# A change to a kernel

A Trainium2 kernel in raw Bass. Each change is traced through the code before it is run; then its result is given, and at the end why.

## The inputs

The reference program's inputs, by name, type and shape:

~~~text
L0_attn_x: float32 [2, 2048, 256]
L0_attn_rms_w: float32 [256]
L0_attn_Wf_w: float32 [256, 256]
L0_attn_Wf_b: float32 [256]
L0_attn_Wzg_w: float32 [256, 256]
L0_attn_Wz_w: float32 [256, 256]
L0_attn_Wga_w: float32 [256, 256]
L0_attn_Wgb_w: float32 [256, 256]
L0_attn_Wout_w: float32 [256, 256]
L0_attn_Wout_b: float32 [256]
L0_ffn_Wr: float32 [256, 4]
L0_ffn_br: float32 [4]
L0_ffn_Wg: float32 [4, 256, 1024]
L0_ffn_Wu: float32 [4, 256, 1024]
L0_ffn_Wd: float32 [4, 1024, 256]
L1_attn_W_in: float32 [1024, 256]
L1_attn_conv_w: float32 [512, 4]
L1_attn_conv_b: float32 [512]
L1_attn_W_x: float32 [160, 512]
L1_attn_W_dt: float32 [512, 128]
L1_attn_b_dt: float32 [512]
L1_attn_A_log: float32 [512, 16]
L1_attn_D: float32 [512]
L1_attn_W_out: float32 [256, 512]
L1_attn_b_out: float32 [256]
L1_ffn_weight: float32 [256, 256]
L1_ffn_bias: float32 [256]
~~~

## The kernel

This version passes the check below. Parts that the changes do not touch are left out, as marked.

~~~python
from contextlib import ExitStack
import concourse.bass as bass
from concourse import mybir
P = 128
B, T, D = 2, 2048, 256
KB = D // P
TILES = B * T // P
TPC = 4
CH = TPC * P
CPB = T // CH
CHUNKS = B * CPB
TPB = T // P
S0 = 256
SB = S0 // P
NE, FF = 4, 1024
FB = FF // P
# ... lines 17 to 22 stand in the diff
EPS = 1e-5
# ... lines 24 to 29 left out
U32 = mybir.dt.uint32
# ... lines 31 to 39 left out
def build(nc, a, out):
    with ExitStack() as ctx:
        def sem(name):
# ... lines 43 to 52 stand in the diff
        w_x = sb(ctx, "w_x", [P, DB, DR + SPLIT + DS])
# ... lines 54 to 61 left out
        dest_u = sb(ctx, "dest_u", [P, TILES], U32)
        top_w = sb(ctx, "top_w", [P, TILES])
        idx4 = sb(ctx, "idx4", [P, TPC], U32)
        neg_half = sb(ctx, "neg_half", [P, TILES])
        l0 = ExitStack()
        x_sb = sb(l0, "x_sb", [P, TILES, D])
# ... lines 68 to 73 left out
        bias_f = sb(l0, "bias_f", [PARTS, 3 * D + PARTS])
# ... lines 75 to 81 stand in the diff
        tmp0 = sb(l0, "tmp0", [P, 4, TILES])
        rstd0 = sb(l0, "rstd0", [P, TILES])
        rr0 = sb(l0, "rr0", [P, TILES])
        rt = sb(l0, "rt", [P, 8, TILES, NE])
# ... lines 86 to 92 stand in the diff
        z_sb = sb(l0, "z_sb", [P, SB, CH], BF16)
        og_sb = sb(l0, "og_sb", [P, SB, CH], BF16)
        h_sb = sb(l0, "h_sb", [P, SB, CH], BF16)
        gated = sb(l0, "gated", [P, SB, CH], BF16)
        carry0 = sb(l0, "carry0", [P, SB], BF16)
# ... lines 98 to 111 stand in the diff
        l0.close()
        l1 = ExitStack()
# ... lines 114 to 122 left out
        x1 = [sb(l1, f"x1_{b}", [P, TPC, D]) for b in range(B)]
        carry1 = [sb(l1, f"carry1_{b}", [P, DS, DB]) for b in range(B)]
        dbu = [sb(l1, f"dbu{i}", [P, DB, CH]) for i in range(2)]
        hst = [sb(l1, f"hst{i}", [P, DB, CH]) for i in range(STATE_BUFS)]
# ... lines 127 to 141 stand in the diff
        ld_small = sem("ld_small")
# ... lines 143 to 146 left out
        zero_set = sem("zero_set")
        pool_passed = sem("pool_passed")
        sp_passed = sem("sp_passed")
        zero_filled = sem("zero_filled")
# ... lines 151 to 174 left out
        mix_added = sem("mix_added")
# ... lines 176 to 182 stand in the diff
        silu_ready = sem("silu_ready")
        hid_ready = sem("hid_ready")
        hid_turned = sem("hid_turned")
# ... lines 186 to 207 stand in the diff
        soft_ready = sem("soft_ready")
# ... lines 209 to 227 left out
        out_ready = sem("out_ready")
# ... lines 229 to 234 left out
        def wait_past(eng, semaphore, value):
            if not isinstance(value, int) or value > 0:
                eng.wait_ge(semaphore, value)
        @block.sync
        def _(sp):
            half = TILES // 2
            for i in range(2):
                for q in range(4):
                    lo = i * half + q * half // 4
                    sp.dma_start(x_sb[:, lo:lo + half // 4, :], a["x"][:, lo:lo + half // 4, :]).then_inc(ld_x[i], 16)
            for t, name in ((cols0, "cols0"), (w_r, "w_r"), (tri, "tri"), (small, "small"), (bias_f, "bias_f"),
                            (ident, "ident")):
# ... lines 247 to 291 stand in the diff
                sp.dma_start(out[:, bass.ds(b * TPB + j * TPC, TPC), :], o_st[:]).then_inc(stored, 16)
            def store_c(q):
                sp.wait_ge(m_free, group(q - 1, G_BC) + 1)
                sp.sem_inc(sp_passed, 1)
                sp.dma_start(c_rows[bass.ds(q, 1), :, :], bc_rows[DS:2 * DS, :]).then_inc(c_stored, 16)
            def load_c(q, m):
                if m == 0:
                    sp.wait_ge(c_stored, 16 * q + 16)
                    sp.sem_inc(sp_passed, 1)
# ... lines 301 to 308 left out
            def scan(q, b, j, ahead, before):
                for m in range(DS // 2):
                    load_c(q, m)
                    if m == 0 and ahead is not None:
                        load_chunk(q + 1, 1 - b, ahead)
                    if m == 5 and before:
# ... lines 315 to 321 stand in the diff
            with sp.Fori(1, CPB - 1) as j:
# ... lines 323 to 326 left out
            store_chunk(CHUNKS - 1, 1, CPB - 1)
# ... lines 328 to 334 stand in the diff
            pool.wait_ge(set_done, 3)
            first, second = slice(0, TILES // 2), slice(TILES // 2, TILES)
            for k, (dst, src, part) in enumerate(((rstd0, 0, first), (rstd0, 0, second), (rr0, 1, slice(0, TILES)))):
# ... lines 338 to 344 stand in the diff
                for i in range(TPC):
                    pool.indirect_dma_start(
# ... lines 347 to 365 stand in the diff
# ... lines 366 to 370 left out
            def result(q, b, h):
                two = slice(2 * h, 2 * h + 2)
# ... lines 373 to 385 stand in the diff
                        gate_y(q - 1)
                    pool.wait_ge(carry_done, g + 1)
                    pool.wait_ge(c_loaded[n // 2 % 2], 64 * q + 16 * (n // 4 + 1))
                    h = hst[n % STATE_BUFS]
                    c = c_bc[:, n % STATE_BUFS, :].unsqueeze(1).broadcast_to([P, DB, CH])
                    pool.tensor_tensor(h[:], h[:], c, ALU.mult).then_inc(hc_ready, 1)
                    if n in (6, 7) and before:
# ... lines 393 to 410 stand in the diff
            def turn_normed(c, u):
                wait_past(act, logits_ready, c - 1)
                for k in range(KB):
                    act.wait_ge(xn_turned, KB * c + k + 1)
                    act.copy(normedT[u][:, k, :], bank[2 * u + k][:]).then_inc(xnT_ready, 1)
# ... lines 416 to 427 left out
            def mixer(c, ahead):
                for s in range(SB):
# ... lines 430 to 435 left out
                    act.activation(sg_z[:, s, :], bank[2 + PROJ_ZG][:], ACT.Sigmoid).then_inc(sig_ready, 1)
                    act.wait_ge(proj_ready, r + PROJ_GA + 1)
# ... lines 438 to 444 stand in the diff
                mixer(c, True)
            mixer(CHUNKS - 1, False)
            def turn_in(j):
                act.wait_ge(xg_turned, j + 1)
                act.copy(xgT, bank[0][:, 0:D]).then_inc(xgT_ready, 1)
            def gate(j, half):
                act.wait_ge(up_ready, 2 * j + half + 1)
                act.activation(silu_g[:, half, :], bank[1 + 2 * half][:], ACT.Silu).then_inc(silu_ready, 1)
            def turn_hidden(j, half):
                act.wait_ge(hid_turned, 2 * j + half + 1)
                act.copy(hidT[:, half * FB // 2:(half + 1) * FB // 2, :], bank[5 + half][:]).then_inc(hidT_ready, 1)
            act.wait_ge(ld_w1, 16 * 7)
# ... lines 457 to 462 stand in the diff
            act.wait_ge(bw_turned, 1)
# ... lines 464 to 477 stand in the diff
            act.wait_ge(layer0_done, 5)
# ... lines 479 to 490 stand in the diff
                    act.activation(g_silu[:], g_silu[:], ACT.Silu).then_inc(gates_ready, 1)
# ... lines 492 to 494 left out
            def x_half(t, d):
                M = take(t, G_X + d)
                act.wait_ge(v_pre, PRE_STEPS * (t + 1) + PRE_HALO)
                act.copy(xpad[:, d, KC - 1:], M[:]).then_inc(m_free, 1)
# ... lines 499 to 563 left out
            def scan(q, b, j, before):
                ahead = j is not None
                for n in range(DS):
                    g = DS * q + n
                    for d in range(DB):
                        u = DB * g + d
                        if n == 0 and d == 0:
                            act.wait_ge(delta_ready, q + 1)
                        act.wait_ge(scan_done, u + 1)
                        act.activation(dA[:, d, :], delta[b][:, d, :], ACT.Exp,
                                       scale=negA[:, d, n:n + 1]).then_inc(dA_ready, 1)
                        if d == 1:
# ... lines 576 to 583 stand in the diff
            scan(1, 1, 1, True)
            with act.Fori(1, CPB - 1) as j:
                for b in range(B):
# ... lines 587 to 593 stand in the diff
        def _(v):
            steps = [0]
            def then(ins):
                steps[0] += 1
                ins.then_inc(v0, 1)
                v.wait_ge(v0, steps[0])
            def statistics(i):
# ... lines 601 to 617 left out
                v.tensor_scalar(tmp0[:, 0, part], var, EPS, None, ALU.add).then_inc(stats_ready, 1)
            def normed_tiles(c, u):
# ... lines 620 to 626 stand in the diff
# ... lines 627 to 668 left out
            def per_expert(x):
# ... lines 670 to 676 stand in the diff
                                 per_expert(br), ALU.add))
            then(v.tensor_reduce(rs[:, 0, :], logits, AX_X, ALU.max))
            v.tensor_tensor(shift, logits, per_tile(rs[:, 0, :]), ALU.subtract).then_inc(shifted, 1)
# ... lines 680 to 703 left out
            then(v.scalar_tensor_tensor(cum, per_expert(start), float(P), cum, ALU.mult, ALU.add))
# ... lines 705 to 710 stand in the diff
                                 start[0:1, 1:NE].unsqueeze(1).broadcast_to([1, n_slot, NE - 1]), ALU.is_ge))
            then(v.tensor_reduce(eidf[:, :, NE - 1], ef, AX_X, ALU.add))
            v.tensor_copy(eid[:], eidf[:, :, NE - 1]).then_inc(eid_ready, 1)
            def mixer(c, b, ahead):
# ... lines 715 to 720 left out
# ... lines 721 to 728 stand in the diff
# ... lines 729 to 748 left out
                for h in range(2):
                    v.wait_ge(mix_ready, 2 * c + h + 1)
                    if h == 0:
# ... lines 752 to 758 stand in the diff
# ... lines 759 to 772 left out
            v.tensor_tensor(bw_t[:], bw_t[:], bw_w, ALU.add).then_inc(bw_ready, 1)
            v.wait_ge(ld_w1, 16 * 7)
            v.tensor_copy(pick[:], pick_f[:]).then_inc(pick_ready, 1)
            def hidden(j, half):
# ... lines 777 to 802 stand in the diff
# ... lines 803 to 807 left out
# ... lines 808 to 843 stand in the diff
                        d = 2 * pair + i
# ... lines 845 to 851 stand in the diff
            def low_part(q, b):
                v.wait_ge(b_high, q + 1)
                low = b_split[b][SPLIT:SPLIT + DS, :]
                v.tensor_tensor(low, shared(G_BC)[SPLIT:SPLIT + DS, :], low.bitcast(F32),
                                ALU.subtract).then_inc(m_free, 1)
# ... lines 857 to 873 stand in the diff
                        v.tensor_copy(halo[1 - b][:], xpad[:, :, CH:CH + KC - 1])
# ... lines 875 to 892 left out
            def result(q, b):
                for h in range(2):
                    two = slice(2 * h, 2 * h + 2)
# ... lines 896 to 904 stand in the diff
                                    bank[4 + n % 2][:].unsqueeze(1).broadcast_to([P, DB, CH]), ALU.mult
# ... lines 906 to 908 left out
                for n in range(DS):
# ... lines 910 to 916 left out
                    for d in range(DB):
                        u = DB * g + d
                        v.wait_ge(dA_ready, u + 1)
                        v.tensor_tensor_scan(h[:, d, :], dA[:, d, :], dbu[n % 2][:, d, :],
                                             carry1[b][:, n, d:d + 1], ALU.mult, ALU.add).then_inc(scan_done, 1)
# ... lines 922 to 943 stand in the diff
        @block.tensor
        def _(pe):
# ... lines 946 to 1022 left out
            mixer(CHUNKS - 1, False)
# ... lines 1024 to 1033 stand in the diff
                    pe.wait_ge(xgT_ready, j + 1)
                for n, w in enumerate((w_g, w_u)):
                    for k in range(KB):
                        ins = pe.matmul(bank[1 + 2 * half + n][:], xgT[:, k, :],
                                        w[:, bass.ds(e * (KB * FF) + (k * FF + half * HALF), HALF)],
                                        start=(k == 0), stop=(k == KB - 1))
                ins.then_inc(up_ready, 1)
            def turn_hidden(j, half):
                pe.wait_ge(hid_ready, 2 * j + half + 1)
                for i in range(FB // 2):
                    ins = pe.transpose(bank[5 + half][:, i * P:(i + 1) * P], hid[:, half, i * P:(i + 1) * P],
                                       ident[:])
# ... lines 1046 to 1052 stand in the diff
                    ins = pe.matmul(bank[7][:, 0:D], hidT[:, i, :], w_d[:, bass.ds(e * (FB * D) + i * D, D)],
                                    start=(i == 0), stop=(i == FB - 1))
# ... lines 1055 to 1087 stand in the diff
                wait_past(pe, m_free, group(turn, g) - 1)
                return shared(g)
            def skip(turn, g, n):
                wait_past(pe, m_free, group(turn, g))
# ... lines 1092 to 1098 stand in the diff
                ins.then_inc(m_full, 1)
# ... lines 1100 to 1163 left out
            def spread(q, b, n):
                g = DS * q + n
                if n == 0:
                    pe.wait_ge(m_free, group(q - 1, G_BC) + 1)
                wait_past(pe, dbu_ready, g - 1)
                pe.matmul(bank[4 + n % 2][:], pick[:, n:n + 1].broadcast_to([2 * SPLIT, P]), b_split[b][:],
                          start=True, stop=True).then_inc(b_spread, 1)
# ... lines 1171 to 1181 left out
            def scan(q, b, ahead, before):
                for n in range(DS):
                    if n + 2 < DS:
                        spread(q, b, n + 2)
                    elif ahead:
                        spread(q + 1, 1 - b, n + 2 - DS)
                    for half in range(2):
                        slot(q, b, 2 * n + half, ahead, True, before)
                        blocks = range(half * DB // 2, (half + 1) * DB // 2)
                        if n >= LAG:
                            add_up(q, n - LAG, blocks)
                        elif before:
                            add_up(q - 1, DS + n - LAG, blocks)
# ... lines 1195 to 1211 left out
# ... lines 1212 to 1218 stand in the diff
# ... lines 1219 to 1225 left out
    def spread(r):
        r = np.asarray(r)
        return np.broadcast_to(r, (P, *r.shape))
    wt = [rows(np.asarray(w).T) for w in (L0_attn_Wf_w, L0_attn_Wzg_w, L0_attn_Wz_w, L0_attn_Wga_w, L0_attn_Wgb_w)]
# ... lines 1230 to 1235 stand in the diff
        "x": rows(np.asarray(L0_attn_x).reshape(B * T, D)),
# ... lines 1237 to 1243 stand in the diff
# ... lines 1244 to 1257 left out
    ins, aps = {}, {}
# ... lines 1259 to 1267 left out
~~~

## The check

Each version is built for the chip and then run in the instruction-level simulator with its race detector on. The run must end, and the outputs must be finite and agree with the reference within bounds. A version can fail by a data race, a semaphore race, a deadlock, NaN or inf, wrong values, a read of memory that it has not written, or a refusal by the build. The simulator fills memory that was never written with NaN and refuses most reads of bytes that still belong to an earlier tile. The race detector takes semaphore waits and drains, with what follows from them, as order. Queue order serves between TensorE's matmuls and transposes, except in the row-tile case below; on another engine it does not order a compute instruction's write after an earlier compute instruction's read, whatever the distance. It also counts as data races, when nothing orders them, two engines on one PSUM bank and 32-partition quadrant, reads included; two matmuls from different row tiles of one tiling mode into one bank and quadrant; and two Pool instructions in which different Q7 cores both read or both write the same 16 partitions, the cores being counted from each operand's start partition. A wait on an engine's compute instruction covers its earlier compute instructions. Most reads of SBUF or PSUM bytes last written under another tensor's name are refused, padding included.

## Change 1, to the kernel above

~~~diff
--- before.py
+++ after.py
@@ -17,6 +17,11 @@
 HALF = FF // 2
 SLOTS = TILES + NE - 1
 ROWS = SLOTS + 1
+FILL = 3
+WIDE = D + 2
+TOKENS = B * T
+XG_BUFS = 4
+POST_BUFS = 3
 DI, DS, DR, KC = 512, 16, 128, 4
 DB = DI // P
 XR = DR + 2 * DS
@@ -43,10 +48,12 @@
             return ctx.enter_context(nc.semaphore(name))
         def sb(stack, name, shape, dt=F32):
             return stack.enter_context(nc.sbuf_tensor(name, shape, dt))
-        sorted_x = nc.dram_tensor("sorted_x", (ROWS * P, D), F32).ap()
-        sorted_y = nc.dram_tensor("sorted_y", (SLOTS * P, D), F32).ap()
+        sorted_x = nc.dram_tensor("sorted_x", (ROWS * P, WIDE), F32).ap()
         c_rows = nc.dram_tensor("c_rows", (CHUNKS, DS, CH), F32).ap()
-        mixed = nc.dram_tensor("mixed", (P, TILES, D), F32).ap()
+        x_mix = nc.dram_tensor("x_mix", (TOKENS, 2 * D), F32).ap()
+        x1_xn = nc.dram_tensor("x1_xn", (TOKENS, 2 * D), F32).ap()
+        x_mix_t = x_mix.rearrange("(p t) d -> p t d", p=P)
+        x1_xn_t = x1_xn.rearrange("(p t) d -> p t d", p=P)
         ident = sb(ctx, "ident", [P, P])
         ones = sb(ctx, "ones", [P, P])
         w_in = sb(ctx, "w_in", [P, KB, 2 * DI])
@@ -75,7 +82,7 @@
         cols0 = sb(l0, "cols0", [P, 2, 2])
         w_r = sb(l0, "w_r", [P, KB, NE])
         tri = sb(l0, "tri", [P, P])
-        small = sb(l0, "small", [P, 2 * NE + TILES + SLOTS + 1])
+        small = sb(l0, "small", [P, 2 * NE + 2 * TILES + SLOTS + 1])
         st0 = sb(l0, "st0", [P, TILES, 6])
         mean0 = sb(l0, "mean0", [P, TILES])
         var0 = sb(l0, "var0", [P, TILES])
@@ -86,7 +93,8 @@
         rs = sb(l0, "rs", [P, 8, TILES])
         eidf = sb(l0, "eidf", [1, SLOTS + 1, NE])
         eid = sb(l0, "eid", [1, SLOTS + 1], I32)
-        xn_st = sb(l0, "xn_st", [P, TPC, D])
+        xn_st = sb(l0, "xn_st", [P, TPC, WIDE])
+        id_u = sb(l0, "id_u", [P, TILES], U32)
         xr_st = sb(l0, "xr_st", [P, TPC, D])
         xT = sb(l0, "xT", [P, KB, CH])
         f_sb = sb(l0, "f_sb", [P, SB, CH], BF16)
@@ -98,14 +106,24 @@
         sg_z = sb(l0, "sg_z", [P, SB, CH])
         sg_a = sb(l0, "sg_a", [P, SB, CH])
         mix_st = rt[:].rearrange("p k t e -> p (k t e)").rearrange("p (t d) -> p t d", d=D)
-        zeros = sg_a[:].rearrange("p s c -> p (s c)").rearrange("p (t d) -> p t d", d=D)
+        empty = sg_a[:].rearrange("p s c -> p (s c)")[:, 0:FILL * WIDE].rearrange("p (t d) -> p t d", d=WIDE)
         normed_st, normedT = [xn_st, xr_st], [xT, sg_z]
         wo_r = f_sb[:].bitcast(F32).rearrange("p s c -> p (s c)").rearrange("p (s d) -> p s d", s=SB)
         xgT = f_sb[:].bitcast(F32).rearrange("p s c -> p (s c)")[:, 0:KB * P].rearrange("p (k t) -> p k t", k=KB)
         silu_g, hid = sg_z, sg_a
-        xg = og_sb[:].bitcast(F32)
+        free0 = x_sb[:].rearrange("p t d -> p (t d)")
+        xg = free0[:, 0:XG_BUFS * WIDE].rearrange("p (u d) -> p u d", d=WIDE)
+        at = XG_BUFS * WIDE
+        xm_in = free0[:, at:at + POST_BUFS * 2 * D].rearrange("p (u d) -> p u d", d=2 * D)
+        at += POST_BUFS * 2 * D
+        row1 = free0[:, at:at + POST_BUFS * 2 * D].rearrange("p (u d) -> p u d", d=2 * D)
+        at += POST_BUFS * 2 * D
+        ye = free0[:, at:at + 2 * D].rearrange("p (u d) -> p u d", d=D)
+        at += 2 * D
+        st_e = free0[:, at:at + POST_BUFS * 6].rearrange("p (u d) -> p u d", d=6)
+        at += POST_BUFS * 6
+        mv_e = free0[:, at:at + POST_BUFS * 4].rearrange("p (u d) -> p u d", d=4)
         hidT = xT[:].rearrange("p k c -> p (k c)").rearrange("p (f t) -> p f t", t=P)
-        ye = h_sb[:].bitcast(F32)
         bw_w, bw_t = gated[:].bitcast(F32), wo_f
         bw_a = sb(l0, "bw_a", [P, KB])
         pick_f = sb(l0, "pick_f", [2 * SPLIT, DS])
@@ -127,15 +145,11 @@
         c_bc = sb(l1, "c_bc", [P, STATE_BUFS, CH])
         soft = sb(l1, "soft", [P, DB, CH])
         y_fin = sb(l1, "y_fin", [P, DB, CH])
-        yg = sb(l1, "yg", [P, TPC, D])
         dA = sb(l1, "dA", [P, DA_BUFS, CH])
         x_ld = soft[:, 0:2, :].rearrange("p a c -> p (a c)").rearrange("p (t d) -> p t d", d=D)
-        mix1 = soft[:, 2:4, :].rearrange("p a c -> p (a c)").rearrange("p (t d) -> p t d", d=D)
         xn2T = [sb(l1, f"xn2T{b}", [P, KB, CH]) for b in range(B)]
         dt_sb = sb(l1, "dt_sb", [P, CH])
         o_st = sb(l1, "o_st", [P, TPC, D])
-        st1 = sb(l1, "st1", [P, TPC, 6])
-        ln1 = sb(l1, "ln1", [P, 8, TPC])
         l1.close()
         bank = [ctx.enter_context(nc.psum_tensor(f"bank{i}", [P, 512], F32)) for i in range(8)]
         ld_x = [sem(f"ld_x{i}") for i in range(2)]
@@ -176,7 +190,14 @@
         mix_stored = sem("mix_stored")
         scattered = sem("scattered")
         eid_ready = sem("eid_ready")
-        xg_loaded = [sem(f"xg_loaded{i}") for i in range(2)]
+        xg_loaded = [sem(f"xg_loaded{i}") for i in range(XG_BUFS)]
+        xm_fetched = [sem(f"xm_fetched{i}") for i in range(POST_BUFS)]
+        row_scattered = [sem(f"row_scattered{i}") for i in range(POST_BUFS)]
+        x_copied = sem("x_copied")
+        x1_made = sem("x1_made")
+        v_post = sem("v_post")
+        var_ready = sem("var_ready")
+        row_ready = sem("row_ready")
         xg_turned = sem("xg_turned")
         xgT_ready = sem("xgT_ready")
         up_ready = sem("up_ready")
@@ -186,22 +207,16 @@
         hidT_ready = sem("hidT_ready")
         down_ready = sem("down_ready")
         ye_ready = sem("ye_ready")
-        ye_stored = [sem(f"ye_stored{i}") for i in range(2)]
         bw_ready = sem("bw_ready")
         bw_turned = sem("bw_turned")
         bwT_ready = sem("bwT_ready")
         layer0_done = sem("layer0_done")
-        x_in = sem("x_in")
-        idx_ready = sem("idx_ready")
-        y_in = sem("y_in")
-        y_silu = sem("y_silu")
+        xn2_in = sem("xn2_in")
+        x1_in = sem("x1_in")
         v_pre = sem("v_pre")
-        var1_ready = sem("var1_ready")
         rstd1_ready = sem("rstd1_ready")
-        xn2_ready = sem("xn2_ready")
         m_full = sem("m_full")
         m_free = sem("m_free")
-        x1_kept = sem("x1_kept")
         tap_ready = sem("tap_ready")
         conv_ready = sem("conv_ready")
         xc_ready = sem("xc_ready")
@@ -247,45 +262,45 @@
                 sp.dma_start(t[:], a[name]).then_inc(ld_small, 16)
             sp.dma_start(w0[:], a["w0"]).then_inc(ld_w0, 16)
             sp.dma_start(wo_f[:], a["wo"]).then_inc(ld_w0, 16)
-            sp.wait_ge(zero_set, 1)
-            for s in range(0, ROWS, TPC):
-                sp.dma_start(sorted_x[s * P:(s + TPC) * P, :].rearrange("(n p) d -> p n d", p=P),
-                             zeros).then_inc(zero_filled, 16)
+            sp.wait_ge(zero_set, 2)
+            for s in range(0, ROWS, FILL):
+                sp.dma_start(sorted_x[s * P:(s + FILL) * P, :].rearrange("(n p) d -> p n d", p=P),
+                             empty).then_inc(zero_filled, 16)
             for t, name in ((w_g, "w_g"), (w_u, "w_u"), (w_d, "w_d")):
                 sp.dma_start(t[:], a[name]).then_inc(ld_moe, 16)
             for t, name in ((w_in, "w_in"), (w_x, "w_x"), (w_dt, "w_dt"), (w_out, "w_out"),
                             (cols1, "cols1"), (negA, "a_log"), (pick_f, "pick")):
                 sp.dma_start(t[:], a[name]).then_inc(ld_w1, 16)
+            for i in range(2):
+                sp.wait_ge(ld_x[i], 64)
+            sp.dma_start(x_mix_t[:, :, 0:D], x_sb[:]).then_inc(x_copied, 16)
             with sp.Fori(0, CHUNKS) as c:
                 sp.wait_ge(mix_added, 2 * c + 2)
-                sp.dma_start(mixed[:, bass.ds(c * TPC, TPC), :], mix_st).then_inc(mix_stored, 16)
+                sp.dma_start(x_mix_t[:, bass.ds(c * TPC, TPC), D:2 * D], mix_st).then_inc(mix_stored, 16)
             sp.wait_ge(mix_ready, 2 * CHUNKS)
             sp.dma_start(bw_w, a["bw_w"]).then_inc(ld_bw, 16)
             sp.wait_ge(scattered, 16 * TILES)
-            def load(j, u):
-                sp.dma_start(xg[:, u, :], sorted_x[bass.ds(j * P, P), :]).then_inc(xg_loaded[u], 16)
-            def store(j, u):
-                sp.wait_ge(ye_ready, j + 1)
-                sp.dma_start(sorted_y[bass.ds(j * P, P), :], ye[:, u, :]).then_inc(ye_stored[u], 16)
-            load(0, 0)
-            load(1, 1)
-            with sp.Fori(0, (SLOTS - 1) // 2) as jj:
-                for u in range(2):
-                    j = 2 * jj + u
-                    sp.wait_ge(xg_turned, j + 1)
-                    load(j + 2, u)
-                    store(j, u)
-            store(SLOTS - 1, 0)
-            sp.wait_ge(mix_stored, 16 * CHUNKS)
-            sp.wait_ge(ye_stored[0], 16 * ((SLOTS + 1) // 2))
-            sp.wait_ge(ye_stored[1], 16 * (SLOTS // 2))
+            sp.wait_ge(x_copied, 16)
+            def load(j):
+                sp.dma_start(xg[:, j % XG_BUFS, :], sorted_x[j * P:(j + 1) * P, :]).then_inc(xg_loaded[j % XG_BUFS], 16)
+            for j in range(XG_BUFS):
+                load(j)
+            for j in range(XG_BUFS, SLOTS):
+                gone = j - XG_BUFS
+                sp.wait_ge(row_scattered[gone % POST_BUFS], 16 * (gone // POST_BUFS + 1))
+                load(j)
+            for j in range(SLOTS - POST_BUFS, SLOTS):
+                sp.wait_ge(row_scattered[j % POST_BUFS], 16 * (j // POST_BUFS + 1))
             sp.sem_inc(layer0_done, 1)
             sp.wait_ge(layer0_done, 5)
             def load_chunk(q, b, j):
                 wait_past(sp, delta_ready, q)
                 sp.sem_inc(sp_passed, 1)
-                sp.dma_start(x_ld, a["x"][:, bass.ds(b * TPB + j * TPC, TPC), :]).then_inc(x_in, 16)
-                sp.dma_start(mix1, mixed[:, bass.ds(b * TPB + j * TPC, TPC), :]).then_inc(x_in, 16)
+                sp.dma_start(x_ld, x1_xn_t[:, bass.ds(b * TPB + j * TPC, TPC), D:2 * D]).then_inc(xn2_in, 16)
+            def load_x1(q, b, j):
+                wait_past(sp, out_ready, 2 * (q - 1))
+                sp.sem_inc(sp_passed, 1)
+                sp.dma_start(x1[b][:], x1_xn_t[:, bass.ds(b * TPB + j * TPC, TPC), 0:D]).then_inc(x1_in, 16)
             def store_chunk(q, b, j):
                 sp.wait_ge(out_ready, 2 * q + 2)
                 sp.sem_inc(sp_passed, 1)
@@ -315,7 +330,10 @@
                         store_chunk(q - 1, 1 - b, before[0])
                     if m == 6 and ahead is not None:
                         store_c(q + 1)
+                    if m == 7 and ahead is not None:
+                        load_x1(q + 1, 1 - b, ahead)
             load_chunk(0, 0, 0)
+            load_x1(0, 0, 0)
             store_c(0)
             scan(0, 0, 0, 0, None)
             scan(1, 1, 0, 1, (0,))
@@ -328,7 +346,8 @@
             sp.wait_ge(stored, 16 * CHUNKS)
         @block.gpsimd
         def _(pool):
-            pool.memset(zeros, 0.0).then_inc(zero_set, 1)
+            pool.memset(empty[:, :, 0:D + 1], 0.0).then_inc(zero_set, 1)
+            pool.memset(empty[:, :, D + 1:D + 2].bitcast(U32), TOKENS).then_inc(zero_set, 1)
             pool.memset(neg_half[:], -0.5).then_inc(set_done, 1)
             pool.memset(ones[:], 1.0).then_inc(set_done, 1)
             pool.memset(ones_b[:], 1.0).then_inc(set_done, 1)
@@ -338,7 +357,7 @@
                 pool.wait_ge(stats_ready, k + 1)
                 pool.tensor_tensor(dst[:, part], tmp0[:, src, part], neg_half[:, part],
                                    ALU.pow).then_inc(rstd_ready, 1)
-            pool.wait_ge(zero_filled, 16 * (ROWS // TPC))
+            pool.wait_ge(zero_filled, 16 * (ROWS // FILL))
             with pool.Fori(0, CHUNKS) as c:
                 pool.wait_ge(st_ready, c + 1)
                 pool.sem_inc(pool_passed, 1)
@@ -347,19 +366,33 @@
                         sorted_x[:], bass.IndirectOffsetOnAxis(idx4[:, i:i + 1], 0), xn_st[:, i, :], None,
                     ).then_inc(scattered, 16)
             pool.wait_ge(scattered, 16 * TILES)
+            def row_id(j):
+                return bass.IndirectOffsetOnAxis(xg[:, j % XG_BUFS, D + 1:D + 2].bitcast(U32), 0)
+            def fetch(j):
+                pool.wait_ge(xg_loaded[j % XG_BUFS], 16 * (j // XG_BUFS + 1))
+                if j >= POST_BUFS:
+                    pool.wait_ge(x1_made, j - POST_BUFS + 1)
+                pool.indirect_dma_start(xm_in[:, j % POST_BUFS, :], None, x_mix[:], row_id(j), bounds_check=TOKENS - 1,
+                                        oob_is_err=False).then_inc(xm_fetched[j % POST_BUFS], 16)
+            def rstd(j):
+                u = j % POST_BUFS
+                pool.wait_ge(var_ready, j + 1)
+                pool.tensor_tensor(mv_e[:, u, 3:4], mv_e[:, u, 2:3], neg_half[:, 0:1], ALU.pow).then_inc(rstd1_ready, 1)
+            def scatter(j):
+                pool.wait_ge(row_ready, j + 1)
+                pool.indirect_dma_start(x1_xn[:], row_id(j), row1[:, j % POST_BUFS, :], None, bounds_check=TOKENS - 1,
+                                        oob_is_err=False).then_inc(row_scattered[j % POST_BUFS], 16)
+            pool.wait_ge(mix_stored, 16 * CHUNKS)
+            pool.wait_ge(x_copied, 16)
+            for j in range(SLOTS + 2):
+                if j < SLOTS:
+                    fetch(j)
+                if 1 <= j <= SLOTS:
+                    rstd(j - 1)
+                if j >= 2:
+                    scatter(j - 2)
             pool.sem_inc(layer0_done, 1)
             pool.wait_ge(layer0_done, 5)
-            def fetch_experts(q):
-                pool.wait_ge(idx_ready, q + 1)
-                wait_past(pool, x1_kept, q)
-                pool.sem_inc(pool_passed, 1)
-                for i in range(TPC):
-                    pool.indirect_dma_start(
-                        yg[:, i, :], None, sorted_y[:], bass.IndirectOffsetOnAxis(idx4[:, i:i + 1], 0),
-                    ).then_inc(y_in, 16)
-            def rstd(q):
-                pool.wait_ge(var1_ready, q + 1)
-                pool.tensor_tensor(ln1[:, 5, :], ln1[:, 4, :], neg_half[:, 0:TPC], ALU.pow).then_inc(rstd1_ready, 1)
             def make_du(q, b):
                 pool.wait_ge(delta_ready, q + 1)
                 pool.tensor_tensor(du[b][:], delta[b][:], xc[b][:], ALU.mult).then_inc(du_ready, 1)
@@ -373,13 +406,12 @@
                 pool.wait_ge(m_free, group(q + 1, G_OUT + h) + 1)
                 pool.tensor_tensor(o_st[:, two, :], o_st[:, two, :], g_silu[:, two, :], ALU.mult).then_inc(out_mul, 1)
                 pool.wait_ge(out_mul, 2 * q + h + 1)
+                pool.wait_ge(x1_in, 16 * q + 16)
                 pool.tensor_tensor(o_st[:, two, :], o_st[:, two, :], x1[b][:, two, :], ALU.add).then_inc(out_ready, 1)
             def prepare(q, b, n):
-                if n == 0:
-                    rstd(q)
                 if n == 12:
                     make_du(q, b)
-            def scan(q, b, ahead, fetch, before):
+            def scan(q, b, ahead, before):
                 for n in range(DS):
                     g = DS * q + n
                     if n == 2 and before:
@@ -393,18 +425,13 @@
                         result(q - 1, 1 - b, n - 6)
                     if ahead:
                         prepare(q + 1, 1 - b, n)
-                    if n == 11 and fetch:
-                        fetch_experts(q + 2)
-            fetch_experts(0)
-            rstd(0)
-            fetch_experts(1)
-            scan(0, 0, True, True, False)
-            scan(1, 1, True, True, True)
+            scan(0, 0, True, False)
+            scan(1, 1, True, True)
             with pool.Fori(1, CPB - 1) as j:
                 for b in range(B):
-                    scan(B * j + b, b, True, True, True)
-            scan(CHUNKS - 2, 0, True, False, True)
-            scan(CHUNKS - 1, 1, False, False, True)
+                    scan(B * j + b, b, True, True)
+            scan(CHUNKS - 2, 0, True, True)
+            scan(CHUNKS - 1, 1, False, True)
         @block.scalar
         def _(act):
             act.wait_ge(ld_small, 16 * 6)
@@ -438,7 +465,7 @@
                     act.activation(sg_a[:, s, :], bank[2 + PROJ_GA][:], ACT.Sigmoid).then_inc(sig_ready, 1)
                 if ahead:
                     turn_inputs(c + 1)
-            act.wait_ge(zero_filled, 16 * (ROWS // TPC))
+            act.wait_ge(zero_filled, 16 * (ROWS // FILL))
             turn_inputs(0)
             mixer(0, True)
             with act.Fori(1, CHUNKS - 1) as c:
@@ -457,6 +484,12 @@
             act.activation(negA[:], negA[:], ACT.Exp).then_inc(a_pre, 1)
             act.wait_ge(a_pre, 1)
             act.mul(negA[:], negA[:], -1.0).then_inc(a_pre, 1)
+            def silu_out(j):
+                act.wait_ge(down_ready, j + 1)
+                if j >= 2:
+                    act.wait_ge(x1_made, j - 1)
+                act.activation(ye[:, j % 2, :], bank[7][:, 0:D], ACT.Silu,
+                               scale=xg[:, j % XG_BUFS, D:D + 1]).then_inc(ye_ready, 1)
             turn_in(0)
             gate(0, 0)
             gate(0, 1)
@@ -464,14 +497,16 @@
             act.copy(bwT[:], bank[7][:].rearrange("p (k o) -> p k o", k=KB)).then_inc(bwT_ready, 1)
             turn_in(1)
             turn_hidden(0, 0)
-            with act.Fori(0, SLOTS - 1) as jj:
-                j = jj + 1
+            for j in range(1, SLOTS):
                 gate(j, 0)
                 turn_hidden(j - 1, 1)
                 gate(j, 1)
-                turn_in(j + 1)
+                if j + 1 < SLOTS:
+                    turn_in(j + 1)
                 turn_hidden(j, 0)
+                silu_out(j - 1)
             turn_hidden(SLOTS - 1, 1)
+            silu_out(SLOTS - 1)
             act.wait_ge(a_pre, 2)
             act.wait_ge(bwT_ready, 1)
             act.sem_inc(layer0_done, 1)
@@ -479,12 +514,7 @@
             def take(turn, g):
                 act.wait_ge(m_full, group(turn, g) + 1)
                 return shared(g)
-            def silus(q, b, j, prepares, gates):
-                if prepares:
-                    act.wait_ge(y_in, 64 * (q + 1) + 64)
-                    for i in range(TPC):
-                        act.activation(yg[:, i, :], yg[:, i, :], ACT.Silu,
-                                       scale=top_w[:, bass.ds((1 - b) * TPB + j * TPC + i, 1)]).then_inc(y_silu, 1)
+            def silus(q, gates):
                 if gates:
                     act.wait_ge(m_free, group(q - 1, G_GATE) + 2)
                     act.activation(z_silu[:], z_silu[:], ACT.Silu).then_inc(gates_ready, 1)
@@ -576,8 +606,7 @@
                             slot(q, b, 2 * n, ahead, True, before)
                     slot(q, b, 2 * n + 1, ahead, True, before)
                     if n == 0:
-                        silus(q, b, j, ahead, before)
-            silus(-1, 1, 0, True, False)
+                        silus(q, before)
             for k in range(2 * DS):
                 slot(-1, 1, k, True, False, False)
             scan(0, 0, 0, False)
@@ -587,7 +616,7 @@
                     scan(B * j + b, b, j + b, True)
             scan(CHUNKS - 2, 0, CPB - 1, True)
             scan(CHUNKS - 1, 1, None, True)
-            silus(CHUNKS, 0, None, False, True)
+            silus(CHUNKS, True)
             for h in range(2):
                 raw_out(CHUNKS, h)
         @block.vector
@@ -620,7 +649,7 @@
                 wait_past(v, xn_turned, KB * (c - 1))
                 for i in range(TPC):
                     t = c * TPC + i
-                    v.tensor_scalar(normed_st[u][:, i, :], x_sb[:, bass.ds(t, 1), :], mean0[:, bass.ds(t, 1)],
+                    v.tensor_scalar(normed_st[u][:, i, 0:D], x_sb[:, bass.ds(t, 1), :], mean0[:, bass.ds(t, 1)],
                                     rstd0[:, bass.ds(t, 1)], ALU.subtract, ALU.mult).then_inc(xn_ready, 1)
             statistics(0)
             v.wait_ge(rstd_ready, 1)
@@ -670,7 +699,8 @@
                 return x.unsqueeze(1).broadcast_to([P, TILES, NE])
             br, prio = small[:, 0:NE], small[:, NE:2 * NE]
             steps128 = small[:, 2 * NE:2 * NE + TILES]
-            slot_no = small[0:1, 2 * NE + TILES:]
+            slot_no = small[0:1, 2 * NE + TILES:2 * NE + TILES + SLOTS + 1]
+            ids = small[:, 2 * NE + TILES + SLOTS + 1:]
             logits, shift, ex, eq, oh, tot, cum = (rt[:, k] for k in range(7))
             v.wait_ge(logits_ready, CHUNKS)
             then(v.tensor_tensor(logits, bank[7][:, 0:TILES * NE].rearrange("p (t e) -> p t e", e=NE),
@@ -705,6 +735,7 @@
             then(v.tensor_tensor(cum, cum, oh, ALU.mult))
             then(v.tensor_reduce(rs[:, 7, :], cum, AX_X, ALU.add))
             then(v.tensor_copy(dest_u[:], rs[:, 7, :]))
+            then(v.tensor_copy(id_u[:], ids))
             n_slot = SLOTS + 1
             ef = eidf[:, :, 0:NE - 1]
             then(v.tensor_tensor(ef, slot_no.unsqueeze(2).broadcast_to([1, n_slot, NE - 1]),
@@ -721,8 +752,10 @@
                 wait_past(v, mix_added, 2 * c)
                 for i in range(TPC):
                     t = c * TPC + i
-                    v.tensor_scalar(xn_st[:, i, :], x_sb[:, bass.ds(t, 1), :], mean0[:, bass.ds(t, 1)],
+                    v.tensor_scalar(xn_st[:, i, 0:D], x_sb[:, bass.ds(t, 1), :], mean0[:, bass.ds(t, 1)],
                                     rstd0[:, bass.ds(t, 1)], ALU.subtract, ALU.mult)
+                v.tensor_copy(xn_st[:, :, D], top_w[:, bass.ds(c * TPC, TPC)])
+                v.tensor_copy(xn_st[:, :, D + 1].bitcast(U32), id_u[:, bass.ds(c * TPC, TPC)])
                 v.tensor_copy(idx4[:], dest_u[:, bass.ds(c * TPC, TPC)]).then_inc(st_ready, 1)
                 for s in range(SB):
                     r = 10 * c + 5 * s
@@ -752,7 +785,7 @@
                         wait_past(v, mix_stored, 16 * c)
                     v.tensor_tensor(mix_st[:, 2 * h:2 * h + 2, :],
                                     bank[7 - h][:].rearrange("p (t d) -> p t d", d=D),
-                                    xn_st[:, 2 * h:2 * h + 2, :], ALU.add).then_inc(mix_added, 1)
+                                    xn_st[:, 2 * h:2 * h + 2, 0:D], ALU.add).then_inc(mix_added, 1)
             for b in range(B):
                 wait_past(v, gated_ready, SB * CPB * b)
                 v.memset(carry0[:], 0.0).then_inc(carry_set, 1)
@@ -777,26 +810,38 @@
                 v.wait_ge(silu_ready, 2 * j + half + 1)
                 v.tensor_tensor(hid[:, half, :], silu_g[:, half, :], bank[2 + 2 * half][:],
                                 ALU.mult).then_inc(hid_ready, 1)
-            def result(j, u, waits):
-                v.wait_ge(down_ready, j + 1)
-                if waits is not None:
-                    v.wait_ge(ye_stored[u], waits)
-                v.tensor_copy(ye[:, u, :], bank[7][:, 0:D]).then_inc(ye_ready, 1)
+            def residual(j):
+                u = j % POST_BUFS
+                x1_e, made = row1[:, u, 0:D], 3 * j
+                v.wait_ge(ye_ready, j + 1)
+                v.wait_ge(xm_fetched[j % POST_BUFS], 16 * (j // POST_BUFS + 1))
+                if j >= POST_BUFS:
+                    v.wait_ge(row_scattered[u], 16 * (j // POST_BUFS))
+                v.tensor_tensor(x1_e, ye[:, j % 2, :], xm_in[:, u, D:2 * D], ALU.mult).then_inc(v_post, 1)
+                v.wait_ge(v_post, made + 1)
+                v.tensor_tensor(x1_e, x1_e, xm_in[:, u, 0:D], ALU.add).then_inc(x1_made, 1)
+                v.wait_ge(x1_made, j + 1)
+                v.bn_stats(st_e[:, u, :], x1_e).then_inc(v_post, 1)
+                v.wait_ge(v_post, made + 2)
+                v.bn_aggr(mv_e[:, u, 0:2], st_e[:, u, :]).then_inc(v_post, 1)
+                v.wait_ge(v_post, made + 3)
+                v.tensor_scalar(mv_e[:, u, 2:3], mv_e[:, u, 1:2], EPS, None, ALU.add).then_inc(var_ready, 1)
+            def normed_row(j):
+                u = j % POST_BUFS
+                v.wait_ge(rstd1_ready, j + 1)
+                v.tensor_scalar(row1[:, u, D:2 * D], row1[:, u, 0:D], mv_e[:, u, 0:1], mv_e[:, u, 3:4], ALU.subtract,
+                                ALU.mult).then_inc(row_ready, 1)
             hidden(0, 0)
             hidden(0, 1)
-            hidden(1, 0)
-            hidden(1, 1)
-            result(0, 0, None)
-            hidden(2, 0)
-            hidden(2, 1)
-            result(1, 1, None)
-            with v.Fori(0, (SLOTS - 3) // 2) as jj:
-                for u in range(2):
-                    j = 3 + 2 * jj + u
-                    hidden(j, 0)
-                    hidden(j, 1)
-                    result(j - 1, u, 16 * (jj + 1))
-            result(SLOTS - 1, (SLOTS - 1) % 2, 16 * ((SLOTS - 1) // 2))
+            for j in range(1, SLOTS):
+                hidden(j, 0)
+                hidden(j, 1)
+                residual(j - 1)
+                if j >= 2:
+                    normed_row(j - 2)
+            residual(SLOTS - 1)
+            normed_row(SLOTS - 2)
+            normed_row(SLOTS - 1)
             v.wait_ge(pick_ready, 1)
             v.wait_ge(bw_ready, 1)
             v.sem_inc(layer0_done, 1)
@@ -808,36 +853,8 @@
             v.wait_ge(scan_set, 6)
             def at(q, step):
                 return PRE_STEPS * q + step
-            def places(q, b, j):
-                wait_past(v, y_in, 64 * q)
-                v.tensor_copy(idx4[:], dest_u[:, bass.ds(b * TPB + j * TPC, TPC)]).then_inc(idx_ready, 1)
-            def residual(q, b):
+            def carry_halo(q, b):
                 v.tensor_copy(xpad[:, :, 0:KC - 1], halo[b][:]).then_inc(v_pre, 1)
-                v.wait_ge(x_in, 32 * q + 32)
-                v.wait_ge(y_silu, TPC * q + TPC)
-                v.tensor_tensor(yg[:], yg[:], mix1, ALU.mult).then_inc(v_pre, 1)
-                v.wait_ge(v_pre, at(q, 2))
-                v.tensor_tensor(yg[:], x_ld, yg[:], ALU.add).then_inc(v_pre, 1)
-                v.wait_ge(v_pre, at(q, 3))
-                for i in range(TPC):
-                    v.bn_stats(st1[:, i, :], yg[:, i, :]).then_inc(v_pre, 1)
-                v.wait_ge(v_pre, at(q, 7))
-                me, qe, mo, qo = (st1[:, :, k] for k in (1, 2, 4, 5))
-                v.tensor_tensor(ln1[:, 0, :], me, mo, ALU.add)
-                v.tensor_tensor(ln1[:, 1, :], me, mo, ALU.subtract)
-                v.tensor_tensor(ln1[:, 2, :], qe, qo, ALU.add).then_inc(v_pre, 1)
-                v.wait_ge(v_pre, at(q, 8))
-                v.tensor_scalar(ln1[:, 3, :], ln1[:, 0, :], 0.5, None, ALU.mult)
-                v.scalar_tensor_tensor(ln1[:, 1, :], ln1[:, 1, :], 0.25, ln1[:, 1, :], ALU.mult, ALU.mult)
-                v.tensor_scalar(ln1[:, 2, :], ln1[:, 2, :], 1.0 / D, EPS, ALU.mult, ALU.add).then_inc(v_pre, 1)
-                v.wait_ge(v_pre, at(q, 9))
-                v.tensor_tensor(ln1[:, 4, :], ln1[:, 2, :], ln1[:, 1, :], ALU.add).then_inc(var1_ready, 1)
-            def normed(q):
-                v.wait_ge(rstd1_ready, q + 1)
-                for i in range(TPC):
-                    ins = v.tensor_scalar(x_ld[:, i, :], yg[:, i, :], ln1[:, 3, i:i + 1], ln1[:, 5, i:i + 1],
-                                          ALU.subtract, ALU.mult)
-                ins.then_inc(xn2_ready, 1)
             def conv(q, b, pair):
                 for k in range(1, KC):
                     for i in range(2):
@@ -845,7 +862,7 @@
                         if k == 1:
                             v.wait_ge(tap_ready, DB * q + d + 1)
                         else:
-                            v.wait_ge(v_pre, at(q, 9 + 2 * ((KC - 2) * pair + k - 2) + i + 1))
+                            v.wait_ge(v_pre, at(q, PRE_HALO + 2 * ((KC - 2) * pair + k - 2) + i + 1))
                         v.scalar_tensor_tensor(soft[:, d, :], xpad[:, d, k:k + CH], cols1[:, d, k:k + 1],
                                                soft[:, d, :], ALU.mult, ALU.add
                                                ).then_inc(v_pre if k < KC - 1 else conv_ready, 1)
@@ -857,17 +874,10 @@
             def make_delta(q, b):
                 v.wait_ge(soft_ready, q + 1)
                 v.tensor_tensor(delta[b][:], delta[b][:], soft[:], ALU.add).then_inc(delta_ready, 1)
-            def keep_x1(q, b):
-                wait_past(v, out_ready, 2 * (q - 1))
-                v.tensor_copy(x1[b][:], yg[:]).then_inc(x1_kept, 1)
             def slot(q, b, k, ahead, before):
                 if ahead:
-                    if k == 19:
-                        keep_x1(q + 1, 1 - b)
                     if k == 2:
-                        residual(q + 1, 1 - b)
-                    if k == 4:
-                        normed(q + 1)
+                        carry_halo(q + 1, 1 - b)
                     if k in (12, 13):
                         conv(q + 1, 1 - b, k - 12)
                     if k == 15:
@@ -896,9 +906,10 @@
                     v.wait_ge(m_free, group(q + 1, G_OUT + h) + 1)
                     v.tensor_tensor(o_st[:, two, :], o_st[:, two, :], g_silu[:, two, :], ALU.mult).then_inc(out_mul, 1)
                     v.wait_ge(out_mul, 2 * q + h + 1)
+                    v.wait_ge(x1_in, 16 * q + 16)
                     v.tensor_tensor(o_st[:, two, :], o_st[:, two, :], x1[b][:, two, :],
                                     ALU.add).then_inc(out_ready, 1)
-            def scan(q, b, ahead, before, fetch_j):
+            def scan(q, b, ahead, before):
                 def inputs(n):
                     v.wait_ge(b_spread, DS * q + n + 1)
                     v.tensor_tensor(dbu[n % 2][:], du[b][:],
@@ -922,22 +933,18 @@
                     v.wait_ge(scan_done, DA_BUFS + DB * g + DB)
                     v.tensor_copy(carry1[b][:, n, :], h[:, :, CH - 1]).then_inc(carry_done, 1)
                     slot(q, b, 2 * n + 1, ahead, before)
-                    if n == 10 and fetch_j is not None:
-                        places(q + 2, b, fetch_j)
             v.sem_inc(scan_done, DA_BUFS)
-            places(0, 0, 0)
             for k in range(2 * DS):
                 slot(-1, 1, k, True, False)
-            places(1, 1, 0)
             v.wait_ge(delta_ready, 1)
             v.tensor_tensor(du[0][:], delta[0][:], xc[0][:], ALU.mult).then_inc(du_ready, 1)
-            scan(0, 0, True, False, 1)
-            scan(1, 1, True, True, 1)
+            scan(0, 0, True, False)
+            scan(1, 1, True, True)
             with v.Fori(1, CPB - 1) as j:
                 for b in range(B):
-                    scan(B * j + b, b, True, True, j + 1)
-            scan(CHUNKS - 2, 0, True, True, None)
-            scan(CHUNKS - 1, 1, False, True, None)
+                    scan(B * j + b, b, True, True)
+            scan(CHUNKS - 2, 0, True, True)
+            scan(CHUNKS - 1, 1, False, True)
             add_skip(CHUNKS - 1, 1)
             gate_y(CHUNKS - 1)
             result(CHUNKS - 1, 1)
@@ -1024,10 +1031,10 @@
             pe.wait_ge(ld_moe, 48)
             pe.wait_ge(eid_ready, 1)
             pe.wait_ge(mix_added, 2 * CHUNKS)
-            def turn_in(j, u, loads):
-                pe.wait_ge(xg_loaded[u], 16 * loads)
+            def turn_in(j):
+                pe.wait_ge(xg_loaded[j % XG_BUFS], 16 * (j // XG_BUFS + 1))
                 for k in range(KB):
-                    ins = pe.transpose(bank[0][:, k * P:(k + 1) * P], xg[:, u, k * P:(k + 1) * P], ident[:])
+                    ins = pe.transpose(bank[0][:, k * P:(k + 1) * P], xg[:, j % XG_BUFS, k * P:(k + 1) * P], ident[:])
                 ins.then_inc(xg_turned, 1)
             def up(j, e, half):
                 if half == 0:
@@ -1046,7 +1053,7 @@
                 ins.then_inc(hid_turned, 1)
             def down(j, e):
                 pe.wait_ge(hidT_ready, 2 * j + 2)
-                if isinstance(j, int) and j == 0:
+                if j == 0:
                     pe.wait_ge(bwT_ready, 1)
                 wait_past(pe, ye_ready, j)
                 for i in range(FB):
@@ -1055,33 +1062,29 @@
                 ins.then_inc(down_ready, 1)
             def expert(j):
                 return pe.value_load(eid[0:1, bass.ds(j, 1)], min_val=0, max_val=NE - 1)
-            turn_in(0, 0, 1)
-            e0 = expert(0)
-            up(0, e0, 0)
-            up(0, e0, 1)
+            turn_in(0)
+            e = expert(0)
+            up(0, e, 0)
+            up(0, e, 1)
             pe.wait_ge(bw_ready, 1)
             for k in range(KB):
                 for o in range(KB):
                     ins = pe.transpose(bank[7][:, k * D + o * P:k * D + (o + 1) * P],
                                        bw_t[:, o, k * P:(k + 1) * P], ident[:])
             ins.then_inc(bw_turned, 1)
-            turn_in(1, 1, 1)
+            turn_in(1)
             turn_hidden(0, 0)
-            def pair(jj):
-                for u in range(2):
-                    j = 1 + 2 * jj + u
-                    e = expert(j)
-                    up(j, e, 0)
-                    turn_hidden(j - 1, 1)
-                    up(j, e, 1)
-                    turn_in(j + 1, u, jj + 2)
-                    down(j - 1, expert(j - 1))
-                    turn_hidden(j, 0)
-            pair(0)
-            with pe.Fori(1, (SLOTS - 1) // 2) as jj:
-                pair(jj)
+            for j in range(1, SLOTS):
+                before, e = e, expert(j)
+                up(j, e, 0)
+                turn_hidden(j - 1, 1)
+                up(j, e, 1)
+                if j + 1 < SLOTS:
+                    turn_in(j + 1)
+                down(j - 1, before)
+                turn_hidden(j, 0)
             turn_hidden(SLOTS - 1, 1)
-            down(SLOTS - 1, expert(SLOTS - 1))
+            down(SLOTS - 1, e)
             pe.sem_inc(layer0_done, 1)
             pe.wait_ge(layer0_done, 5)
             def claim(turn, g):
@@ -1092,7 +1095,7 @@
                 pe.sem_inc(m_full, n)
                 pe.sem_inc(m_free, n)
             def turn_xn2(t, k):
-                pe.wait_ge(xn2_ready, t + 2)
+                pe.wait_ge(xn2_in, 16 * (t + 2))
                 M = claim(t, G_XNT + k)
                 for i in range(TPC):
                     ins = pe.transpose(M[:, i * P:(i + 1) * P], x_ld[:, i, k * P:(k + 1) * P], ident[:])
@@ -1212,7 +1215,7 @@
 L0_SB = 5
 L0_STEPS = SB * L0_SB
 PRE_HALO = 1
-PRE_STEPS = 9 + DB * (KC - 2)
+PRE_STEPS = PRE_HALO + DB * (KC - 2)
 def kernel(L0_attn_x, L0_attn_rms_w, L0_attn_Wf_w, L0_attn_Wf_b, L0_attn_Wzg_w, L0_attn_Wz_w, L0_attn_Wga_w,
            L0_attn_Wgb_w, L0_attn_Wout_w, L0_attn_Wout_b, L0_ffn_Wr, L0_ffn_br, L0_ffn_Wg, L0_ffn_Wu, L0_ffn_Wd,
            L1_attn_W_in, L1_attn_conv_w, L1_attn_conv_b, L1_attn_W_x, L1_attn_W_dt, L1_attn_b_dt, L1_attn_A_log,
@@ -1230,6 +1233,7 @@
     experts = [np.stack([rows(np.asarray(w)[e]) for e in range(NE)], 1).reshape(P, -1)
                for w in (L0_ffn_Wg, L0_ffn_Wu, L0_ffn_Wd)]
     consts = np.concatenate([np.arange(NE, 0, -1), P * np.arange(TILES), np.arange(SLOTS + 1)]).astype(np.float32)
+    ids = (np.arange(P)[:, None] * TILES + np.arange(TILES)).astype(np.float32)
     w_xT = np.asarray(L1_attn_W_x).T
     w_xT = np.concatenate([w_xT, w_xT[:, DR:DR + DS]], 1)
     arrays = {
@@ -1237,7 +1241,7 @@
         "cols0": np.stack([rows(L0_attn_rms_w), rows(L0_attn_Wf_b)], 2),
         "w_r": rows(L0_ffn_Wr),
         "tri": np.triu(np.ones((P, P), np.float32), 1),
-        "small": np.concatenate([spread(L0_ffn_br), spread(consts)], 1),
+        "small": np.concatenate([spread(L0_ffn_br), spread(consts), ids], 1),
         "bias_f": np.concatenate([np.broadcast_to(np.concatenate([np.asarray(c) for c in (
             L0_attn_Wout_b, L1_ffn_bias, L1_attn_b_out)]), (PARTS, 3 * D)), np.eye(PARTS, dtype=np.float32)], 1),
         "ident": np.eye(P, dtype=np.float32),
~~~

### Trace

1. The diff, in order.
- Constants: FILL=3, WIDE=258, TOKENS=4096, XG_BUFS=4, POST_BUFS=3.
- DRAM: `sorted_x` widened; `x_mix` and `x1_xn` added; `sorted_y` and `mixed` removed.
- SBUF: `small` grows, `xn_st` is 258 wide, `id_u` is new, `empty` replaces `zeros`. `xg`, `xm_in`, `row1`, `ye`, `st_e` and `mv_e` become views of `x_sb`. `yg`, `st1`, `ln1` go.
- Semaphores: rings `xg_loaded`, `xm_fetched`, `row_scattered`; singles `x_copied`, `x1_made`, `v_post`, `var_ready`, `row_ready`, `xn2_in`, `x1_in`.
- SP: fill, `x_mix` stores, slot loads, `load_chunk`, new `load_x1`.
- Pool: two memsets, gather/rstd/scatter pipeline, `x1_in` wait in `result`.
- Act: `silu_out`; the layer 1 `silus` shrinks. Vector: id and weight columns, `residual`, `normed_row`, `carry_halo`. PE: unrolled slots, `xn2_in` wait.
- Host: `ids`, PRE_STEPS.

2. Sizes. TILES=32, SLOTS=35, ROWS=36, so there are 12 fills and both waits ask for 16*12. `empty` takes 774 of 1024 floats. `small` is 8+64+36=108; the host gives 4+(4+32+36)+32=108. The views in `x_sb` take 1032+1536+1536+512+18+12=4646 of 8192 floats. All fit.

3. Row numbers. `ids` is p*32+t, and `x_mix.rearrange("(p t) d -> p t d", p=P)` puts (p,t) at row p*32+t; `x1_xn_t` is the same. Values up to 4095 are exact in fp32, so the Vector conversion to U32 is exact. Padding rows carry 4096, above `bounds_check=TOKENS - 1`, with `oob_is_err=False`. Are their skipped `xm_in` rows unwritten? These bytes belong to `x_sb`, fully loaded under that name, so they are finite; their scatter is skipped too.

4. `empty`: the memsets cover columns 0..256 and 257, both starting at partition 0, and `sp.wait_ge(zero_set, 2)` takes both. `xn_st` columns 256 and 257 are written before the `st_ready` increment in the same chunk, and that wait covers earlier Vector instructions. `id_u` is closed by `then`. The exact lines producing `top_w` are left out.

5. When may `x_sb` be overwritten? SP loads `xg` after `scattered` 16*32 and `x_copied` 16. Pool scatters chunk 7 only after `st_ready` 8, which follows the last Vector read of `x_sb`. The later writers of `xm_in`, `ye` and `row1` all follow an `xg_loaded` wait. This closes.

6. Slot ring. For j=4, SP waits for `row_scattered[0]` at 16, meaning slot 0 is scattered. That follows `row_ready`, `ye_ready`, `down_ready` and the gather, so PE, Act and Pool have finished with `xg[0]`. For j=34, gone=30 and the wait is `row_scattered[0]` at 176; slot 30 is the eleventh on it. `fetch(j)` waits for `x1_made` j-2, so slot j-3 has consumed `xm_in` and its `xm_fetched`. `residual(j)` waits for the scatter of j-3 before touching `row1`, and the same wait covers the old `mv_e` reads. Increments on each ring semaphore are therefore ordered.

7. `v_post` gains three per slot: multiply, `bn_stats`, `bn_aggr`; the waits are 3j+1, 3j+2, 3j+3, and the add is waited for through `x1_made`. `ye` has two buffers: `silu_out(j)` waits for `x1_made` j-1, so slot j-2 is done. `down(j)` waits for `ye_ready` j before rewriting bank 7. `act.activation` takes a [P,1] fp32 scale, which the Trainium skill's ScalarE page allows.

8. Deadlock? In trip j, PE `turn_in(j + 1)` needs load j+1, hence scatter j-3. Pool does that in its trip j-1, after `normed_row(j-3)` and `rstd(j-2)`. These rest on `residual(j-2)`, in Vector trip j-1, and `silu_out(j-2)`, in Act trip j-1. PE has issued `down(j-2)` by then. No cycle; j=34 skips `turn_in`.

9. PSUM and shared work buffers. `turn_hidden` on PE waits for `hid_ready` before the same half of banks 1 to 4 is rewritten. `up(j)` waits for `xgT_ready` before bank 0 is reused. `down(j-1)` waits for `hidT_ready` 2j, so bank 5 is free for the next half 0. These close.

10. End of layer 0. SP waits for the last three scatters, 32, 33 and 34, then increments `layer0_done`; Pool has waited for `mix_stored` 128 and `x_copied`. The DRAM reads of `x1_xn` follow `layer0_done` 5. Ordered.

11. `xn2_in`. `load_chunk(q)` waits for `delta_ready` q, and chunk q-1's delta needs its transposes, which needed `xn2_in` 16q. So only one load on this semaphore is in flight. PE waits for 16*(t+2), which for t=q-1 is 16(q+1). PRE_STEPS is 1+8=9: one halo increment and eight convolution increments; pair 0, k=2 waits for the halo plus i+1. Both close.

12. `x1_in`. SP issues `load_x1(0, 0, 0)` before `store_c(0)`, then in scan 0 at m=7 `load_x1(1, 1, 0)`. The guard is `wait_past(sp, out_ready, 2 * (q - 1))`, which for q=1 is 0 and emits no wait. Pool's `result(0)` in scan 1 does `pool.wait_ge(x1_in, 16 * q + 16)`, which is 16. Does anything make load 1 start after load 0 has landed? The only waits on `x1_in` are in `result`, and `result(0)` runs in scan 1, not before SP's m=7 of scan 0. Other semaphores SP waits on are incremented by work that does not read `x1`.

13. A middle trip: q=3. Load 4 waits for `out_ready` 6, meaning `result(2)` is done; that proved `x1_in` 48, loads 0 to 2. Load 3 was issued in scan 2 and is not proved complete. Loads 3 and 4 may be in flight together when `result(3)` waits for 64. The buffer itself is safe, since `out_ready` 6 means chunk 2's read of `x1[0]` is finished. The count is not safe.

14. Can SP's queue order rescue it? The Trainium skill's DMA page says completion is not FIFO per issuing engine, and warns that with two DMAs in flight sharing a semaphore the later one's early engine completions can fill the earlier one's count. Both loads span 128 partitions and 16 engines. The wait for 16 can thus be met by increments of load 0 and load 1 mixed, and `x1[0]` may still be incomplete at the add. The left-out lines of `load_c` belong to the earlier version, which had no `x1_in`, so they cannot order it.

15. Weighing. The layer 0 rewrite closes on its rings and no earlier failure appears. The fault found is the single `x1_in` shared by two unordered loads, first for loads 0 and 1. In time the first load will normally land long before, so values would likely be right; the fault is one of order in the semaphore, with a possible stale read of `x1` behind it. The forecast is a semaphore race at the `x1_in` wait.

Verdict before the run: it fails with a semaphore race (chance of passing: 23 in 100).

### Result

The version passed the check. It also gave the right result on a Trainium2 chip.

## Why change 1 passed

A near version failed with a data race:

~~~text
RaceCondition: Single-core race (core 0)
READ(x_sb) without proper synchronization with prior op WRITE(x_sb) that updates ld_x0 to 16, but this READ only waited on ld_x0 >= 0. Both are SDMA packets (numbered per (queue, engine) ring, over the whole run, in the order their producers registered them): prior is packets on HWDGE queue of SP (qSPDynamicHW) engines 0,1,2,3,4,5,6,7,8,9,10,11,12,13,14,15 (#0 on engine 0); current is packets on HWDGE queue of SP (qSPDynamicHW) engines 0,1,2,3,4,5,6,7,8,9,10,11,12,13,14,15 (#38 on engine 0): same ring (engine 0), but no packet from #0 up to (not including) #38 carries DMB, and a bit on the lat [cut]
[cut]
~~~

From that version to this one:

~~~diff
--- before.py
+++ after.py
@@ -272,4 +272,6 @@
                             (cols1, "cols1"), (negA, "a_log"), (pick_f, "pick")):
                 sp.dma_start(t[:], a[name]).then_inc(ld_w1, 16)
+            for i in range(2):
+                sp.wait_ge(ld_x[i], 64)
             sp.dma_start(x_mix_t[:, :, 0:D], x_sb[:]).then_inc(x_copied, 16)
             with sp.Fori(0, CHUNKS) as c:
@@ -356,5 +358,5 @@
                 pool.tensor_tensor(dst[:, part], tmp0[:, src, part], neg_half[:, part],
                                    ALU.pow).then_inc(rstd_ready, 1)
-            pool.wait_ge(zero_filled, 16 * (ROWS // TPC))
+            pool.wait_ge(zero_filled, 16 * (ROWS // FILL))
             with pool.Fori(0, CHUNKS) as c:
                 pool.wait_ge(st_ready, c + 1)
@@ -464,5 +466,5 @@
                 if ahead:
                     turn_inputs(c + 1)
-            act.wait_ge(zero_filled, 16 * (ROWS // TPC))
+            act.wait_ge(zero_filled, 16 * (ROWS // FILL))
             turn_inputs(0)
             mixer(0, True)
~~~

The place most easily broken is SP's new copy `sp.dma_start(x_mix_t[:, :, 0:D], x_sb[:])`, which reads all of `x_sb`. The eight input loads went out earlier on the same queue, four on each `ld_x[i]`, so each semaphore is complete at 64. `sp.wait_ge(ld_x[i], 64)` for both values of i makes SP wait until every load has landed.

The near version lacks that loop. It also waits for only 16 * (36 // 4) = 144 of the 192 that the twelve fills add to `zero_filled`, which the printed part of the message does not name. Its message names a READ of `x_sb` against the WRITE that brings `ld_x0` to 16, with the reader having waited only for `ld_x0 >= 0`. Both are on SP's queue. Before the copy stand 8+6+2+12+3+7 = 38 DMAs, so #38 is likely the copy and #0 the first load, if each DMA counts once. The rule comes from the message and the Trainium skill's DMA page: one queue does not order a DMA's read after an earlier DMA's write.

The blamed `x1_in` also holds. By the DMA page, a semaphore increment lands only after every earlier write from that SDMA engine. `store_c(0)` follows `load_x1(0, 0, 0)` and moves 16 rows, hence 16 engines, and SP waits `c_stored` to 16 before it issues load 1. Which edge the detector used is likely this one, not shown.

The trace in hindsight. Step 14 went wrong. It took "completion is not FIFO" from the DMA page and left out the sentence beside it on strongly ordered increments. It also dismissed `load_c`, whose printed `sp.wait_ge(c_stored, 16 * q + 16)` proves load 0 landed before load 1.

Step 12 assumed only a wait on `x1_in` could order the loads. Step 13's "not safe" is false too, and so are step 15's "two unordered loads" and its forecast. Load 3 is followed by `load_chunk` for chunk 4, a 128-partition DMA. PE waits for it with `pe.wait_ge(xn2_in, 16 * (t + 2))`, and `store_c(4)` waits for chunk 4's `G_BC` group in `m_free`. Only then, at m=7, is load 4 issued. All 16 engines had therefore finished load 3.

Step 5 examined who overwrites `x_sb`, but no step asked who completes the writes that the new SP copy reads. That was the real risk, and the near version fails there.

To carry over. When a change adds a DMA that reads a buffer loaded earlier on the same queue, look for a wait to the full count of those loads. When two DMAs share a semaphore, check whether a full wait on a later DMA on the same queue over the same 16 engines, before the second is issued, already proves the first landed.
